# Convolutional attention over images followed by a top-two mixture-of-experts layer

A Trainium2 kernel in raw Bass, and a series of changes to it. Each change is traced through the code, then its result is given.

The kernel runs one program per engine, ordered only by semaphores, and loops over `B = 8` images. Each batch computes attention for one image while `route(prev, s)` spreads the routing of the previous image over the Vector engine's pairs: step 37 turns the `prefix` sums in `MX` into row slots and advances the per-expert counters in `run`. The routed rows are held in `xr[0]` and `xr[1]` and sent to `rows_d` by indirect DMAs counted in `s_sc[0]` and `s_sc[1]`; `xt`, the next input image, shares the bytes of `xr[1]`. After the batches, `tile_list` turns the counters into `e_list` and `r_list`. A loop of `NT` tiles then loads rows from `rows_d` and expert weights from `wall`, applies the two layers, and `combine` adds the two results for every token.

## The inputs

The reference program's inputs, by name, type and shape:

~~~text
x: float32 [8, 128, 32, 32]
L0_conv_wq: float32 [256, 128, 1, 1]
L0_conv_wk: float32 [256, 128, 3, 3]
L0_conv_wv: float32 [256, 128, 3, 3]
L0_conv_mix: float32 [8, 8]
L0_conv_wo: float32 [256, 256, 1, 1]
L0_conv_bo: float32 [256]
L0_ffn_Wr: float32 [128, 8]
L0_ffn_br: float32 [8]
L0_ffn_ln_g: float32 [8, 128]
L0_ffn_ln_b: float32 [8, 128]
L0_ffn_W1: float32 [8, 128, 512]
L0_ffn_b1: float32 [8, 512]
L0_ffn_W2: float32 [8, 512, 128]
L0_ffn_b2: float32 [8, 128]
~~~

## The kernel

This version passes the check below. Parts that the changes do not touch are left out, as marked.

~~~python
import numpy as np
import concourse.bass as bass
from concourse import mybir
from contextlib import ExitStack
B, C, IMG = 8, 128, 32
TOK = IMG * IMG
HEADS, DH = 8, 32
INNER = HEADS * DH
TAPS = 9
PAD = IMG + 2
EXP, HID = 8, 512
SCALE = DH ** -0.5
P = 128
NB = 512
QC = 4
QT = TOK // QC
KC = TOK // P
UNITS = HEADS * QC
MROW = 3 * DH
VW = INNER + 2
HK = HID // P
NTOK = B * TOK
ROW = C + 2
WROW = (2 * HID + HK, 2 * HID + 1)
NT = 2 * NTOK // NB + EXP - 1
NROWS = EXP * NTOK + 8 * NB
FILL = KC * P
MW = (KC + 1) * EXP
NRK = 53
def wait(eng, sem, count):
    if isinstance(count, int) and count <= 0:
        return
    eng.wait_ge(sem, count)
def build(nc, x, wq, wk, wv, mix, wo, bo, wr, br, ln_g, ln_b, w1, b1, w2, b2,
          pos2, rot_cos, rot_sin, rank, out):
    f32, f32r, i32, u32 = mybir.dt.float32, mybir.dt.float32r, mybir.dt.int32, mybir.dt.uint32
    ALU, ACT, AX = mybir.AluOpType, mybir.ActivationFunctionType, mybir.AxisListType.X
    x_d = x.rearrange("b c h w -> b c (h w)")
    out_d = out.rearrange("b c h w -> b c (h w)")
    mid_d = nc.dram_tensor("mid", (B, C, TOK), f32, kind="Internal").ap()
    rows_d = nc.dram_tensor("rows", (NROWS, ROW), f32, kind="Internal").ap()
    yrows_d = nc.dram_tensor("yrows", (2 * NTOK, C), f32, kind="Internal").ap()
    def f(ap):
        return ap.bitcast(f32)
    def bc(ap, shape):
        return ap.to_broadcast(shape)
    ctx = ExitStack()
    with ctx:
        attn = ExitStack()
        def sem(name):
            return ctx.enter_context(nc.semaphore(name))
        def keep(name, shape, dt):
            return ctx.enter_context(nc.sbuf_tensor(name, shape, dt))
        def a_sb(name, shape, dt):
            return attn.enter_context(nc.sbuf_tensor(name, shape, dt))
        PV = [ctx.enter_context(nc.psum_tensor(f"PV{i}", [P, NB], f32)) for i in range(2)]
        ST = [ctx.enter_context(nc.psum_tensor(f"ST{i}", [P, 2 * NB], f32)) for i in range(2)]
        MX = ctx.enter_context(nc.psum_tensor("MX", [P, 2 * NB], f32))
# ... lines 59 to 64 left out
        vec_row = keep("vec_row", [EXP, 3, C], f32)
        b1_row = keep("b1_row", [EXP * HK, P], f32)
        wr_sb = keep("wr_sb", [C, EXP], f32)
        wr_c = keep("wr_c", [C, EXP], f32)
        br_row = keep("br_row", [1, EXP], f32)
        rank_row = keep("rank_row", [1, EXP], f32)
        vec_col = keep("vec_col", [P, 3, EXP], f32)
        b1_col = keep("b1_col", [P, EXP * HK], f32)
        br_sb = keep("br_sb", [P, EXP], f32)
        rank_sb = keep("rank_sb", [P, EXP], f32)
# ... lines 75 to 90 left out
        slot = keep("slot", [P, 2 * KC], u32)
        run = keep("run", [P, EXP], f32)
        ebase = keep("ebase", [P, EXP], f32)
        xr = [keep(f"xr{i}", [P, KC, ROW], f32) for i in range(2)]
        xt = xr[1][:, :, :].rearrange("p a b -> p (a b)")[:, 0:TOK]
# ... lines 96 to 127 left out
        RAWC = C * TAPS
        raw_c = [[raw[:, (2 * w + oc) * RAWC:(2 * w + oc + 1) * RAWC] for oc in range(2)] for w in range(2)]
        raw_q = [raw[:, 4 * RAWC + oc * C:4 * RAWC + (oc + 1) * C] for oc in range(2)]
        raw_o = [raw[:, 4 * RAWC + 2 * C + oc * INNER:4 * RAWC + 2 * C + (oc + 1) * INNER] for oc in range(2)]
        def ln_x(n):
            return acc[:, 0:4, :].rearrange("p a b -> p (a b)") if isinstance(n, int) and n == 0 else src[:, 0, 0, :]
        def ln_s(n):
            return acc[:, 4:8, :].rearrange("p a b -> p (a b)") if isinstance(n, int) and n == 0 else src[:, 1, 0, :]
        rot_a = [E32[:, i, 0:NB] for i in range(2)]
        rot_s = [E32[:, i, NB:2 * NB] for i in range(2)]
        vt = [a_sb(f"vt{i}", [P, NB], f32) for i in range(2)]
        oh = Eh[:, 1, 0:4, :].rearrange("p a b -> p (a b)").rearrange("p (c t) -> p c t", c=2)
        ol = El[:, 1, 0:4, :].rearrange("p a b -> p (a b)").rearrange("p (c t) -> p c t", c=2)
        attn_end = attn.pop_all()
        attn_end.close()
        wraw = keep("wraw", [P, 2 * EXP * HID], f32)
        thr = keep("thr", [P, 2 * EXP], f32)
        jt = keep("jt", [P, NT + 1], f32)
        ltri = keep("ltri", [P, EXP, EXP], f32)
        cnt, tiles, cum, drop = (keep(n, [P, EXP], f32) for n in ("cnt", "tiles", "cum", "drop"))
        cmp = keep("cmp", [P, EXP, 2 * EXP], f32)
        cml = keep("cml", [P, EXP, EXP], f32)
        ge = keep("ge", [P, NT + 1, EXP], f32)
        gd = keep("gd", [P, NT + 1, EXP], f32)
        e_f = keep("e_f", [P, NT + 1], f32)
        r_f = keep("r_f", [P, NT + 1], f32)
        e_list = keep("e_list", [P, NT + 1], i32)
        r_list = keep("r_list", [P, NT + 1], i32)
        wall = [keep(f"wall{i}", [P, EXP, WROW[i]], f32r) for i in range(2)]
        wt = [[keep(f"wt{i}{par}", [P, WROW[i]], f32r) for par in range(2)] for i in range(2)]
        xrow = [keep(f"xrow{i}", [P, 4, ROW], f32) for i in range(4)]
        idx = [keep(f"idx{i}", [P, 4], u32) for i in range(2)]
        xnh = [keep(f"xnh{i}", [P, NB], f32r) for i in range(2)]
        xnl = [keep(f"xnl{i}", [P, NB], f32r) for i in range(2)]
        h32 = keep("h32", [P, 2, HK, NB], f32)
        hh = keep("hh", [P, 2, HK, NB], f32r)
        hl = keep("hl", [P, 2, HK, NB], f32r)
        yev = [keep(f"yev{i}", [P, NB], f32) for i in range(2)]
        yrow = [keep(f"yrow{i}", [P, 4, C], f32) for i in range(2)]
        w1raw = wraw[:, 0:EXP * HID].rearrange("p (e h) -> p e h", e=EXP)
        w2raw = wraw[:, EXP * HID:2 * EXP * HID].rearrange("p (e k d) -> p e k d", e=EXP, k=HK)
        w1h, w1l = (wall[0][:, :, i * HID:(i + 1) * HID] for i in range(2))
        w2h, w2l = (wall[1][:, :, i * HID:(i + 1) * HID] for i in range(2))
        mid_sb = wraw[:, :].rearrange("p (b t) -> p b t", b=B)
        done = f(wall[0][:, :, :]).rearrange("p e w -> p (e w)")
        y12 = [[done[:, (2 * i + c) * NB:(2 * i + c + 1) * NB].rearrange("p (i d) -> p i d", d=C) for c in range(2)] for i in range(4)]
        ob = [f(wall[1][:, :, :]).rearrange("p e w -> p (e w)")[:, i * NB:(i + 1) * NB] for i in range(4)]
        H = [ST[k // 2][:, k % 2 * NB:(k % 2 + 1) * NB] for k in range(HK)]
        Y, YT = PV[0][:, :], PV[1][:, :]
        XT = [MX[:, i * NB:(i + 1) * NB] for i in range(2)]
        s_const = sem("s_const")
        s_ones = sem("s_ones")
        s_negid = sem("s_negid")
        s_wload = sem("s_wload")
        s_tload = sem("s_tload")
# ... lines 183 to 186 left out
        s_mix = sem("s_mix")
        s_xt = sem("s_xt")
        s_mean = sem("s_mean")
        s_cent = sem("s_cent")
# ... lines 191 to 242 left out
        s_px = sem("s_px")
        s_pr = sem("s_pr")
        s_slot = sem("s_slot")
        s_xc = sem("s_xc")
        s_sc = [sem(f"s_sc{i}") for i in range(2)]
        t_load = sem("t_load")
        t_vec = sem("t_vec")
# ... lines 250 to 257 left out
        t_x = [sem(f"t_x{i}") for i in range(4)]
        t_w = [[sem(f"t_w{i}{par}") for par in range(2)] for i in range(2)]
        t_xt = sem("t_xt")
        t_xnh, t_xnl = sem("t_xnh"), sem("t_xnl")
# ... lines 262 to 282 left out
        def _(sp):
            sp.dma_start(xt, x_d[0, :, :]).then_inc(s_xt, 16)
            for w, d in enumerate((wk, wv)):
                for oc in range(2):
# ... lines 287 to 302 left out
            def stacks(b, h):
                par, c, r = h % 2, h // 4, h % 4 * DH
                if h == 0:
                    wait(sp, s_rlo, b * 8 + 6)
                wait(sp, s_st, b * 64 + 8 * h - 8)
                for row, part in enumerate((2, 3, 2)):
                    sp.dma_start(f(kst[par][row * DH:(row + 1) * DH, :]), src[r:r + DH, part, c, :]).then_inc(s_stk[par], 16)
                for row, part in enumerate((0, 0, 1)):
                    sp.dma_start(f(qst[par][row * DH:(row + 1) * DH, :]), src[r:r + DH, part, c, :]).then_inc(s_stk[par], 16)
            def store_mid(b, done):
                for hf in range(2):
                    wait(sp, s_gate, done + hf)
                    sp.dma_start(mid_d[b, :, hf * NB:(hf + 1) * NB], xg[:, hf * NB:(hf + 1) * NB]).then_inc(s_mid, 16)
            def fill(i):
                if i == 0:
                    wait(sp, s_const, 13)
                sp.dma_start(rows_d[i * FILL:(i + 1) * FILL, :].rearrange("(p r) c -> p (r c)", r=KC),
                             xr[0][:, :, :].rearrange("p a b -> p (a b)")).then_inc(s_fill, 16)
            def batch(b):
                nxt = 1 if isinstance(b, int) else (b + 1) % B
                ready = 1 if isinstance(b, int) else sp.snap(b + 1)
                x_next = x_d[nxt, :, :] if isinstance(b, int) else x_d[sp.snap(nxt), :, :]
                stacks(b, 0)
                if not isinstance(b, int):
                    store_mid(b - 1, sp.snap(b * 2 - 1))
                    wait(sp, s_mid, sp.snap(b * 32))
                    wait(sp, s_rt, sp.snap(b + 0))
                sp.dma_start(xg[:, :], x_d[b, :, :]).then_inc(s_xg, 16)
                for h in range(1, HEADS):
                    stacks(b, h)
                    if isinstance(b, int):
                        for i in range((h - 1) * 10, min(h * 10, NROWS // FILL)):
                            fill(i)
                wait(sp, s_xin, ready)
                if not isinstance(b, int):
                    for i in range(2):
                        wait(sp, s_sc[i], sp.snap(b * 16 * KC))
                sp.dma_start(xt, x_next).then_inc(s_xt, 16)
            batch(0)
            with sp.Fori(1, B) as b:
                batch(b)
            wait(sp, s_cv, 12 * B)
            sp.dma_start(w1raw, w1.rearrange("e d h -> d e h")).then_inc(t_load, 16)
            sp.dma_start(w2raw, w2.rearrange("e (k p) d -> p e k d", p=P)).then_inc(t_load, 16)
            wait(sp, s_xin, B + 1)
            store_mid(B - 1, 2 * B - 1)
            wait(sp, s_mid, 32 * B)
            def load_x(j):
                wait(sp, t_yw, j - 3)
                wait(sp, t_ix, j - 3)
                r = sp.value_load(r_list[0:1, j:j + 1], min_val=0, max_val=NROWS - NB)
                sp.dma_start(xrow[j % 4][:, :, :].rearrange("p i c -> p (i c)"),
                             rows_d[bass.ds(r, NB), :].rearrange("(p i) c -> p (i c)", i=4)).then_inc(t_x[j % 4], 16)
            def load_w(i, j):
                e = sp.value_load(e_list[0:1, j:j + 1], min_val=0, max_val=EXP - 1)
                sp.dma_start(f(wt[i][j % 2][:, :]), f(wall[i][:, :, :])[:, bass.ds(e, 1), :].rearrange("p a w -> p (a w)")
                             ).then_inc(t_w[i][j % 2], 16)
            def load_mid(b):
                sp.dma_start(mid_sb[:, b, :], mid_d[b, :, :]).then_inc(t_mid, 16)
            wait(sp, t_list, 2)
            wait(sp, t_whi, 2 * EXP)
            wait(sp, t_wlo, 2 * EXP)
# ... lines 365 to 369 left out
            for i in range(2):
                wait(sp, s_sc[i], 16 * KC * B)
            for j in range(3):
                load_x(j)
# ... lines 374 to 406 left out
        def _(pool):
# ... lines 408 to 426 left out
            nc.gpsimd.iota(code[:, :, :], [[-NTOK, 2], [-P, KC]], base=2 * NTOK, channel_multiplier=-1,
                           allow_small_or_imprecise_dtypes=True).then_inc(s_tri, 1)
            nc.gpsimd.iota(ebase[:, :], [[NTOK, EXP]], base=0, channel_multiplier=0,
                           allow_small_or_imprecise_dtypes=True).then_inc(s_tri, 1)
            def add(n, k, p):
# ... lines 432 to 450 left out
            def scatter(n, i):
                c, g = i // KC, i % KC
                nc.gpsimd.indirect_dma_start(
                    out=rows_d[:, :], out_offset=bass.IndirectOffsetOnAxis(ap=slot[:, i:i + 1], axis=0),
                    in_=xr[c][:, g, :], in_offset=None).then_inc(s_sc[c], 16)
            def pair(n0, prev=None, part=None):
                for k in range(2 * QC):
# ... lines 458 to 467 left out
            def batch(b):
                for g in range(8):
                    rotate(b, g)
                if isinstance(b, int):
                    with pool.Fori(0, HEADS // 2) as hp:
                        pair(b * UNITS + hp * 8)
                else:
                    for hp in range(HEADS // 2):
                        pair(b * UNITS + hp * 8, b - 1, hp)
# ... lines 477 to 522 left out
        SB = 4
        @block.tensor
        def _(pe):
# ... lines 526 to 539 left out
            def prepare(n, k):
# ... lines 541 to 545 left out
                if k == 2:
                    wait(pe, s_xt, (n + 1) * 16)
                if k == 3:
                    wait(pe, s_cent, n * 2 + 1)
# ... lines 550 to 566 left out
            def prepared(n, k):
                if k in (2, 3):
                    wait(pe, s_cent, n * 2 + k - 1)
                if k == 4:
                    wait(pe, s_rsq, n * 10 + 1)
                if k == 5:
                    wait(pe, s_xn, n * 3 + 1)
# ... lines 574 to 612 left out
            def route_in(n):
                wait(pe, s_gate, n * 2 + 2)
                for j in range(KC):
                    last = nc.tensor.transpose(MX[:, j * P:(j + 1) * P], xg[:, j * P:(j + 1) * P], ident[:, :])
                last.then_inc(s_rx, 1)
                for j in range(KC):
                    last = mm(PV[0][:, j * EXP:(j + 1) * EXP], xg[:, j * P:(j + 1) * P], wr_c[:, :], True, True)
                last.then_inc(s_rt, 1)
            def prefix(n, red=None):
                wait(pe, s_mk, n + 1)
                if red is None:
                    wait(pe, s_xr, n + 1)
                else:
                    wait(pe, s_red, red)
                mm(MX[:, 0:MW], tri[:, :], mask[:, :], True, False)
                for i in range(1, KC + 1):
                    last = mm(MX[:, i * EXP:MW], ones_sq[:, :], mask[:, 0:MW - i * EXP], False, i == KC)
                last.then_inc(s_px, 1)
# ... lines 631 to 637 left out
            def max_scores(n, k, p, head=None):
                st, q, _ = par_of(k)
                if p == 0:
                    wait(pe, s_mrow, n)
                    if q == 0:
                        wait(pe, s_stk[st], head)
                else:
                    wait(pe, s_red, 2 * n + 1)
                for i in range(2):
                    last = mm(MX[:, i * NB:(i + 1) * NB], qst[st][0:MROW, q * QT + p * P:q * QT + (p + 1) * P],
                              kst[st][0:MROW, i * NB:(i + 1) * NB], True, True)
                last.then_inc(s_mx, 1)
# ... lines 650 to 674 left out
                    last = mm(PV[p][:, 0:VW], hi, vh[:, jc, :], False, jc == KC - 1)
                if KC - 1 in jcs:
                    last.then_inc(s_pv, 1)
            def pair(n0, stk_next, last=False, b=None, split=None, route=None):
                if split is not None:
                    wait(pe, s_vlo, split)
                for k in range(2 * QC):
                    n = n0 + k
                    head = stk_next[(k + 2) // QC] if (k + 2) % QC == 0 else None
                    for p in range(2):
                        values(n, k, p, range(0, 2))
                        if p == 0 and not (last and k == 7):
                            max_row(n + 1, k + 1)
                        if last and p == 1:
                            if 2 <= k <= 6:
                                prepare(b + 1, k)
                        if route is not None and k == 1 and p == 1:
                            prefix(route, 2 * n + 5)
                        values(n, k, p, range(2, 4))
                        if not (last and k == 7):
                            scores(n + 1, k + 1, p)
                        if not (last and k >= 6):
                            if last and p == 1:
                                prepared(b + 1, k)
                            if route is not None and k == 1 and p == 1:
                                wait(pe, s_pr, route + 2)
                            max_scores(n + 2, k + 2, p, head)
                        values(n, k, p, range(4, KC))
            def batch(b):
                prev = None if isinstance(b, int) else b - 1
                n = b * UNITS
                for g in range(4):
                    conv(b, g)
                if prev is not None:
                    out_transpose(prev, 0)
                conv(b, 4)
                if prev is not None:
                    out_project(prev, 0)
                    out_transpose(prev, 1)
                conv(b, 5)
                conv(b, 6)
                if prev is not None:
                    out_project(prev, 1)
                conv(b, 7)
                conv(b, 8)
                if prev is not None:
                    route_in(prev)
                conv(b, 9)
                if prev is not None:
                    wait(pe, s_xr, b + 0)
                max_scores(n, 0, 0, b * 384 + 96)
                if prev is not None:
                    wait(pe, s_lg, b + 0)
                v_transpose(b, 0)
                conv(b, 10, range(0, 5))
                max_scores(n, 0, 1)
                conv(b, 10, range(5, TAPS))
                v_transpose(b, 1)
                max_row(n, 0)
                conv(b, 11, range(0, 5))
                max_scores(n + 1, 1, 0)
                scores(n, 0, 0)
                conv(b, 11, range(5, TAPS))
                v_transpose(b, 2)
                max_scores(n + 1, 1, 1)
                v_transpose(b, 3)
                scores(n, 0, 1)
                def heads_next(hp):
                    return [None, b * 384 + hp * 96 + 96, b * 384 + hp * 96 + 192]
                if prev is None:
                    with pe.Fori(0, HEADS // 2 - 1) as hp:
                        pair(n + hp * 8, heads_next(hp), split=b * 4 + 4)
                else:
                    for hp in range(HEADS // 2 - 1):
                        pair(n + hp * 8, heads_next(hp), split=b * 4 + 4, route=prev if hp == 1 else None)
                pair(n + UNITS - 8, [None, b * 384 + 384, None], True, b)
            pe.wait_ge(s_const, 10)
# ... lines 752 to 765 left out
            for i in range(3):
                nc.tensor.transpose(PV[1][:, i * EXP:(i + 1) * EXP], vec_row[:, i, :], ident[0:EXP, 0:EXP])
            nc.tensor.transpose(PV[1][:, 32:64], b1_row[:, :], ident[0:EXP * HK, 0:EXP * HK])
            mm(PV[1][:, 64:64 + EXP], ones_row[:, :], br_row[:, :], True, True)
            mm(PV[1][:, 96:96 + EXP], mean_w[:, :], wr_sb[:, :], True, True)
# ... lines 771 to 775 left out
            def bias_through(experts):
                for e in experts:
                    for k in range(HK):
                        c = e * HK + k
                        last = mm(ST[1][:, c:c + 1], w1raw[:, e, k * P:(k + 1) * P], vec_col[:, 1, e:e + 1], True, True)
                last.then_inc(t_lnb, 1)
            def x_transpose(j):
                wait(pe, t_x[j % 4], 16 * (j // 4 + 1))
                wait(pe, t_xnl, j - 1)
                for i in range(4):
                    last = nc.tensor.transpose(XT[j % 2][:, i * P:(i + 1) * P], xrow[j % 4][:, i, 0:C], ident[:, :])
                last.then_inc(t_xt, 1)
            def hidden(j):
                w = wt[0][j % 2]
                wait(pe, t_w[0][j % 2], 16 * (j // 2 + 1))
                wait(pe, t_xnl, j + 1)
                for k in range(HK):
                    wait(pe, t_gl, 4 * j - 3 + k)
                    split3(H[k], w[:, k * P:(k + 1) * P], w[:, HID + k * P:HID + (k + 1) * P],
                           xnh[j % 2][:, :], xnl[j % 2][:, :], True, True).then_inc(t_h, 1)
            def y_transpose(j):
# ... lines 797 to 801 left out
            def project(j):
                w = wt[1][j % 2]
                wait(pe, t_w[1][j % 2], 16 * (j // 2 + 1))
                wait(pe, t_ye, j)
                for k in range(HK):
                    if k % 2 == 0:
                        wait(pe, t_hl, 2 * j + k // 2 + 1)
                    last = split3(Y, w[:, k * P:(k + 1) * P], w[:, HID + k * P:HID + (k + 1) * P],
                                  hh[:, j % 2, k, :], hl[:, j % 2, k, :], k == 0, k == HK - 1)
                last.then_inc(t_y, 1)
            def combine(t):
                wait(pe, t_c[t % 4], 32 * (t // 4 + 1))
                wait(pe, t_ob, t - 1)
                for i in range(4):
                    o = XT[t % 2][:, i * P:(i + 1) * P]
                    mm(o, y12[t % 4][0][:, i, :], ident[:, :], True, False)
                    last = mm(o, y12[t % 4][1][:, i, :], ident[:, :], False, True)
                last.then_inc(t_cs, 1)
            out_transpose(B - 1, 0)
            pe.wait_ge(t_load, 32)
            bias_through(range(0, 2))
            out_project(B - 1, 0)
            out_transpose(B - 1, 1)
            bias_through(range(2, 5))
            out_project(B - 1, 1)
            bias_through(range(5, EXP))
            route_in(B - 1)
            prefix(B - 1)
            pe.wait_ge(s_pr, B + 1)
            pe.wait_ge(t_colv, 2)
            x_transpose(0)
            x_transpose(1)
            hidden(0)
            for j in range(NT):
                if j + 2 < NT:
                    x_transpose(j + 2)
                if j + 1 < NT:
                    hidden(j + 1)
                if j > 0:
                    y_transpose(j - 1)
                project(j)
            y_transpose(NT - 1)
            for t in range(2 * B):
                combine(t)
        @block.scalar
        def _(act):
            def copy(o, i, func=ACT.Copy, **kw):
                return nc.scalar.activation(o, i, func, **kw)
            act.wait_ge(s_const, 10)
            copy(negid[:, :], ident[:, :], scale=-1.0).then_inc(s_negid, 1)
            act.wait_ge(s_tri, 1)
            copy(tri[:, :], vt[0][:, 0:P]).then_inc(s_trir, 1)
            def weights(gs):
                for g in gs:
# ... lines 856 to 876 left out
                wait(act, s_wo, n * 2 + hf + 1)
                if hf == 1:
                    wait(act, s_gate, n * 2 + 1)
                copy(eg[:, :], MX[:, NB:2 * NB], ACT.Exp, bias=nbo[:, 0:1], scale=-1.0).then_inc(s_eg, 1)
            def v_copy(b, g):
                wait(act, s_cv, b * 12 + 8 + g + 1)
                if g >= 2:
                    wait(act, s_vT, b * 4 + g - 1)
                copy(vt[g % 2][:, :], conv_bank(g)).then_inc(s_vt, 1)
            def v_hi(b, g):
                c, hf = g // 2, g % 2
                wait(act, s_vT, b * 4 + g + 1)
                copy(vh[:, 4 * hf:4 * hf + 4, c * P:(c + 1) * P],
                     PV[g % 2][:, :].rearrange("p (j o) -> p j o", o=P)).then_inc(s_vhi, 1)
            def row_copy(n, k):
                st, q, _ = par_of(k)
                wait(act, s_mt, n + 1)
                copy(qst[st][MROW:MROW + 1, q * QT:(q + 1) * QT], MX[MROW:MROW + 1, 0:QT]).then_inc(s_mrow, 1)
            def exps(n, k, p):
                wait(act, s_st, 2 * n + p + 1)
                copy(Eh[:, k % 2, 4 * p:4 * p + 4, :].rearrange("p a b -> p (a b)"), ST[p][:, :], ACT.Exp, scale=SCALE)
                wait(act, s_lo, 2 * n + p - 1)
                copy(E32[:, p, :], ST[p][:, :], ACT.Exp, scale=SCALE).then_inc(s_ex, 1)
            def row_transposed(n):
                wait(act, s_rx, n + 1)
                wait(act, s_xt, 16 * n + 32)
                wait(act, s_fill, 16 * (NROWS // FILL))
                copy(xr[0][:, :, 0:C], MX[:, :].rearrange("p (a c) -> p a c", c=C)).then_inc(s_xr, 1)
            def row_norm(n, g):
                wait(act, s_fac, n + 1)
                copy(xr[0][:, g, 0:C], xr[0][:, g, 0:C], ACT.Identity, bias=shift[:, g:g + 1],
                     scale=ny[:, KC + g:KC + g + 1]).then_inc(s_nx, 1)
            def second_exp(n):
                wait(act, s_rd, n + 1)
                copy(r_e[:, :], r_d[:, :], ACT.Exp).then_inc(s_re, 1)
            def pair(n0, last=False, b=None, route=None):
                for k in range(2 * QC):
                    if not (last and k == 7):
                        row_copy(n0 + k + 1, k + 1)
                        for p in range(2):
                            exps(n0 + k + 1, k + 1, p)
                        if last and k == 3:
                            square(b + 1)
                    else:
                        input_hi(b + 1)
                    if route is not None:
                        if k == 0:
                            second_exp(route)
                        if k in (1, 2):
                            for g in range(4 * k - 4, 4 * k):
                                row_norm(route, g)
            def batch(b):
                prev = None if isinstance(b, int) else b - 1
                rot_hi(b, 0)
                if prev is not None:
                    out_hi(prev, 0)
                for g in range(1, 4):
                    rot_hi(b, g)
                if prev is not None:
                    gate_exp(prev, 0)
                    out_hi(prev, 1)
                rot_hi(b, 4)
                rot_hi(b, 5)
                if prev is not None:
                    gate_exp(prev, 1)
                rot_hi(b, 6)
                rot_hi(b, 7)
                v_copy(b, 0)
                if prev is not None:
                    row_transposed(prev)
                v_copy(b, 1)
                v_hi(b, 0)
                v_copy(b, 2)
                v_hi(b, 1)
                row_copy(b * UNITS, 0)
                exps(b * UNITS, 0, 0)
                v_copy(b, 3)
                v_hi(b, 2)
                v_hi(b, 3)
                exps(b * UNITS, 0, 1)
                if prev is None:
                    with act.Fori(0, HEADS // 2 - 1) as hp:
                        pair(b * UNITS + hp * 8)
                else:
                    for hp in range(HEADS // 2 - 1):
                        pair(b * UNITS + hp * 8, route=prev if hp == 1 else None)
                pair(b * UNITS + UNITS - 8, True, b)
            square(0)
# ... lines 965 to 982 left out
            def gelus(j):
                i = j % 2
                for k in range(HK):
                    wait(act, t_h, 4 * j + k + 1)
                    if k == 0:
                        wait(act, t_hl, 2 * j - 2)
                        wait(act, t_y, j - 1)
                    copy(h32[:, i, k, :], H[k], ACT.Gelu, bias=f(wt[0][i][:, 2 * HID + k:2 * HID + k + 1])).then_inc(t_gl, 1)
                    if k == 2:
                        wait(act, t_gl, 4 * j + 2)
                        copy(hh[:, i, 0:2, :].rearrange("p a b -> p (a b)"),
                             h32[:, i, 0:2, :].rearrange("p a b -> p (a b)")).then_inc(t_hh, 1)
            def y_out(j):
                wait(act, t_y, j + 1)
                wait(act, t_yt, j - 1)
                copy(yev[j % 2][:, :], Y, ACT.Identity, bias=f(wt[1][j % 2][:, 2 * HID:2 * HID + 1])).then_inc(t_ye, 1)
            out_hi(B - 1, 0)
            act.wait_ge(t_load, 32)
# ... lines 1001 to 1022 left out
        def _(dve):
# ... lines 1024 to 1114 left out
            def each(v):
                return v.rearrange("p (o e) -> p o e", o=1).to_broadcast([P, KC, EXP])
# ... lines 1117 to 1120 left out
            def route(n, s):
# ... lines 1122 to 1170 left out
                    tt(r_o1[all3], r_c[all3], over(r_m[:, 1, :]), ALU.is_equal).then_inc(s_rk, 1)
                if s == 27:
                    wait(dve, s_rk, base + 36)
                    stt(r_l2[all3], r_o1[all3], -3.0e38, lg[all3], ALU.mult, ALU.add).then_inc(s_rk, 1)
                if s == 28:
                    wait(dve, s_rk, base + 37)
                    nc.vector.tensor_reduce(r_m[:, 2, :], r_l2[all3], AX, ALU.max).then_inc(s_rk, 1)
                if s == 29:
                    wait(dve, s_rk, base + 38)
                    tt(r_d[:, :], r_m[:, 2, :], r_m[:, 0, :], ALU.subtract).then_inc(s_rd, 1)
                    tt(r_c[all3], r_l2[all3], over(r_m[:, 2, :]), ALU.is_equal).then_inc(s_rk, 1)
                if s == 30:
                    wait(dve, s_rk, base + 39)
                    tt(r_c[all3], r_c[all3], each(rank_sb[:, :]), ALU.mult).then_inc(s_rk, 1)
                if s == 31:
                    wait(dve, s_rk, base + 40)
                    nc.vector.tensor_reduce(r_m[:, 3, :], r_c[all3], AX, ALU.max).then_inc(s_rk, 1)
                if s == 32:
                    wait(dve, s_rk, base + 41)
                    tt(r_o2[all3], r_c[all3], over(r_m[:, 3, :]), ALU.is_equal).then_inc(s_rk, 1)
                if s == 33:
                    wait(dve, s_rk, base + 42)
                    tt(mask[:, 0:KC * EXP].rearrange("p (a e) -> p a e", e=EXP), r_o1[all3], r_o2[all3], ALU.add).then_inc(s_mk, 1)
                if s == 37:
                    wait(dve, s_px, n + 1)
                    wait(dve, s_pr, n + 1)
                    tt(r_sl[all3], MX[:, 0:KC * EXP].rearrange("p (a e) -> p a e", e=EXP), each(run[:, :]), ALU.add).then_inc(s_rk, 1)
                    wait(dve, s_rk, base + 43)
                    tt(run[:, :], run[:, :], MX[:, KC * EXP:MW], ALU.add).then_inc(s_pr, 1)
                if s == 38:
                    wait(dve, s_re, n + 1)
                    ts(r_s[:, :], r_e[:, :], 1.0, None, ALU.add).then_inc(s_rk, 1)
                if s == 39:
                    wait(dve, s_rk, base + 44)
                    nc.vector.reciprocal(xr[0][:, :, C + 1], r_s[:, :]).then_inc(s_rk, 1)
                if s == 40:
                    wait(dve, s_rk, base + 45)
                    tt(xr[1][:, :, C + 1], r_e[:, :], xr[0][:, :, C + 1], ALU.mult).then_inc(s_rk, 1)
                    nc.vector.tensor_copy(xr[0][:, :, C], code[:, 0, :]).then_inc(s_rk, 1)
                    nc.vector.tensor_copy(xr[1][:, :, C], code[:, 1, :]).then_inc(s_rk, 1)
                if s == 41:
                    wait(dve, s_rk, base + 48)
                    ts(code[:, :, :], code[:, :, :], float(-TOK), None, ALU.add).then_inc(s_rk, 1)
                    tt(r_c[all3], r_o1[all3], r_sl[all3], ALU.mult).then_inc(s_rk, 1)
                if s == 42:
                    wait(dve, s_rk, base + 50)
                    nc.vector.tensor_reduce(slotf[:, 0, :], r_c[all3], AX, ALU.add).then_inc(s_rk, 1)
                    tt(r_l2[all3], r_o2[all3], r_sl[all3], ALU.mult).then_inc(s_rk, 1)
                if s == 43:
                    wait(dve, s_rk, base + 52)
                    nc.vector.tensor_reduce(slotf[:, 1, :], r_l2[all3], AX, ALU.add).then_inc(s_rk, 1)
# ... lines 1222 to 1224 left out
            def pair(n0, h0, last=False, b=None, prev=None, slots=None):
                for k in range(2 * QC):
                    n, head = n0 + k, h0 + k // QC
                    for p in range(2):
# ... lines 1229 to 1236 left out
                        if slots is not None:
                            route(prev, slots + 4 * k + 2 * p)
                        if not (last and k == 7):
                            exp_lo(n + 1, k + 1, p)
                        if slots is not None:
                            route(prev, slots + 4 * k + 2 * p + 1)
                        if last and 2 <= k <= 6 and p == 0:
                            prepare(b + 1, k)
            def batch(b):
                prev = None if isinstance(b, int) else b - 1
                n = b * UNITS
                rotate(b, 0)
                for g in range(1, 4):
                    rotate(b, g)
                    rot_lo(b, g - 1)
                    if g == 1 and prev is not None:
                        out_lo(prev, 0)
                rot_lo(b, 3)
                rotate(b, 4)
                if prev is not None:
                    gate(prev, 0)
                    out_lo(prev, 1)
                rot_lo(b, 4)
                rotate(b, 5)
                rot_lo(b, 5)
                rotate(b, 6)
                if prev is not None:
                    gate(prev, 1)
                rot_lo(b, 6)
                rotate(b, 7)
                rot_lo(b, 7)
                if prev is not None:
                    logits(prev)
                take_max(n, 0, 0)
                v_lo(b, 0)
                take_max(n, 0, 1)
                v_lo(b, 1)
                if prev is not None:
                    wait(dve, s_tr, prev * 4 + 4)
                    nc.vector.memset(acc[:, :, :], 0.0)
                take_max(n + 1, 1, 0)
                exp_lo(n, 0, 0)
                v_lo(b, 2)
                v_lo(b, 3)
                take_max(n + 1, 1, 1)
                exp_lo(n, 0, 1)
                if prev is None:
                    with dve.Fori(0, HEADS // 2 - 1) as hp:
                        pair(n + hp * 8, hp * 2)
                else:
                    for hp in range(HEADS // 2 - 1):
                        pair(n + hp * 8, hp * 2, prev=prev, slots=32 * hp if hp < 2 else None)
                pair(n + UNITS - 8, HEADS - 2, True, b)
            prepare(0, 2)
            prepare(0, 3)
            prepare(0, 4)
            weights(range(0, 2))
            prepare(0, 5)
            prepare(0, 6)
            dve.wait_ge(s_tload, 16 * 5)
            prepare(0, 7)
            weights(range(2, 6))
            input_lo(0)
            weights(range(6, len(setup)))
            dve.wait_ge(s_mixp, 1)
            nc.vector.tensor_copy(mix_sb[:, :], PV[0][:, 0:HEADS * HEADS]).then_inc(s_mix, 1)
            ts(nbo[:, :], bo_sb[:, 1:2], -1.0, None, ALU.mult).then_inc(s_mix, 1)
            dve.wait_ge(s_xin, 1)
            nc.vector.memset(acc[:, :, :], 0.0).then_inc(s_nrm, 2)
            dve.wait_ge(t_col, 1)
            nc.vector.tensor_copy(vec_col[:, :, :].rearrange("p a e -> p (a e)"), PV[1][:, 0:3 * EXP])
            nc.vector.tensor_copy(br_sb[:, :], PV[1][:, 64:64 + EXP])
            dve.wait_ge(s_tri, 3)
            nc.vector.tensor_copy(run[:, :], ebase[:, :]).then_inc(s_pr, 1)
            tt(wr_c[:, :], wr_sb[:, :], PV[1][:, 96:96 + EXP], ALU.subtract)
            nc.vector.tensor_copy(rank_sb[:, :], PV[1][:, 80:80 + EXP])
            nc.vector.tensor_copy(b1_col[:, :], PV[1][:, 32:64]).then_inc(t_colv, 1)
            batch(0)
            with dve.Fori(1, B) as b:
                batch(b)
            def weights_lo(experts):
                for e in experts:
                    dve.wait_ge(t_whi, 2 * e + 2)
                    stt(w1l[:, e, :], w1raw[:, e, :], vec_col[:, 0, e:e + 1], f(w1h[:, e, :]),
                        ALU.mult, ALU.subtract).then_inc(t_wlo, 1)
                    tt(w2l[:, e, :], w2raw[:, e, :, :].rearrange("p k d -> p (k d)"), f(w2h[:, e, :]),
                       ALU.subtract).then_inc(t_wlo, 1)
            def tile_list():
                dve.wait_ge(t_cst, 4)
                dve.wait_ge(s_pr, B + 1)
                def link(i, instruction):
                    instruction.then_inc(t_lk, 1)
                    dve.wait_ge(t_lk, i)
                def rows(v, m, n):
                    return v.rearrange("p (o n) -> p o n", o=1).to_broadcast([P, m, n])
                def cols(v, m, n):
                    return v.rearrange("p (m o) -> p m o", o=1).to_broadcast([P, m, n])
                link(1, tt(cnt[:, :], run[:, :], ebase[:, :], ALU.subtract))
                link(2, tt(cmp[all3], cols(cnt[:, :], EXP, 2 * EXP), rows(thr[:, :], EXP, 2 * EXP), ALU.is_gt))
                link(3, nc.vector.tensor_reduce(tiles[:, :], cmp[all3], AX, ALU.add))
                link(4, tt(cml[all3], ltri[all3], rows(tiles[:, :], EXP, EXP), ALU.mult))
                link(5, nc.vector.tensor_reduce(cum[:, :], cml[all3], AX, ALU.add))
                link(6, ts(drop[:, :], tiles[:, :], float(-NB), float(NTOK), ALU.mult, ALU.add))
                link(7, tt(ge[all3], cols(jt[:, :], NT + 1, EXP), rows(cum[:, :], NT + 1, EXP), ALU.is_ge))
                link(8, tt(gd[all3], ge[all3], rows(drop[:, :], NT + 1, EXP), ALU.mult))
                link(9, nc.vector.tensor_reduce(e_f[:, :], ge[all3], AX, ALU.add))
                ts(e_list[:, :], e_f[:, :], float(EXP - 1), None, ALU.min).then_inc(t_list, 1)
                link(10, nc.vector.tensor_reduce(r_f[:, :], gd[all3], AX, ALU.add))
                stt(r_list[:, :], jt[:, :], float(NB), r_f[:, :], ALU.mult, ALU.add).then_inc(t_list, 1)
            def split2(j):
                wait(dve, t_xnh, j + 1)
                tt(xnl[j % 2][:, :], XT[j % 2], f(xnh[j % 2][:, :]), ALU.subtract).then_inc(t_xnl, 1)
            def gelu_lo(j, half):
                i = j % 2
                low, exact, high = (t[:, i, 2 * half:2 * half + 2, :].rearrange("p a b -> p (a b)") for t in (hl, h32, hh))
# ... lines 1352 to 1379 left out
            for s in range(1, 45):
                route(B - 1, s)
            tile_list()
            dve.wait_ge(t_lnb, 3)
            tt(b1_col[:, :], ST[1][:, 0:EXP * HK], b1_col[:, :], ALU.add).then_inc(t_colv, 1)
            dve.wait_ge(t_colv, 2)
            nc.vector.tensor_copy(f(wall[0][:, :, 2 * HID:2 * HID + HK]), b1_col[:, :].rearrange("p (e k) -> p e k", k=HK))
            nc.vector.tensor_copy(f(wall[1][:, :, 2 * HID:2 * HID + 1]), vec_col[:, 2, :].rearrange("p (e o) -> p e o", o=1)).then_inc(t_colv, 1)
            weights_lo(range(2, EXP))
            split2(0)
# ... lines 1390 to 1404 left out
_INS = ["x", "L0_conv_wq", "L0_conv_wk", "L0_conv_wv", "L0_conv_mix", "L0_conv_wo", "L0_conv_bo",
        "L0_ffn_Wr", "L0_ffn_br", "L0_ffn_ln_g", "L0_ffn_ln_b", "L0_ffn_W1", "L0_ffn_b1", "L0_ffn_W2", "L0_ffn_b2"]
def position_tables():
# ... lines 1408 to 1425 left out
    return [np.ascontiguousarray(t, dtype=one) for t in (
        pos2, np.tile(cos, (P // DH, 1)), np.tile(sin * sign, (P // DH, 1)), rank)]
def kernel(**inputs):
# ... lines 1429 to 1433 left out
    def give(name, a):
        arrays[name] = a
        args.append(nc.dram_tensor(name, a.shape, _mybir.dt.from_np(a.dtype), kind="ExternalInput").ap())
# ... lines 1437 to 1440 left out
    args.append(nc.dram_tensor("out_0_dram", (B, C, IMG, IMG), _mybir.dt.float32, kind="ExternalOutput").ap())
# ... lines 1442 to 1445 left out
~~~

## The check

Each version is built for the chip and then run in the instruction-level simulator with its race detector on. The run must end, and the outputs must be finite and agree with the reference within bounds. A version can fail by a data race (a PSUM bank conflict among them), a semaphore race, a deadlock, NaN or inf, wrong values, a read of memory that it has not written, or a refusal by the build. The simulator fills memory that was never written with NaN and refuses most reads of bytes that still belong to an earlier tile.

## Change 1, to the kernel above

~~~diff
--- before.py
+++ after.py
@@ -697,7 +697,7 @@
                             if last and p == 1:
                                 prepared(b + 1, k)
                             if route is not None and k == 1 and p == 1:
-                                wait(pe, s_pr, route + 2)
+                                wait(pe, s_pr, route + 1)
                             max_scores(n + 2, k + 2, p, head)
                         values(n, k, p, range(4, KC))
             def batch(b):
~~~

In `pair` on the tensor engine, the wait on `s_pr` between `prefix` and the next `max_scores` is lowered from `route + 2` to `route + 1`. Two things are to be checked: whether `s_pr` reaches the awaited count only after step 37 of `route` has finished reading `MX`, and whether the update of `run` adds the totals that `prefix` left in `MX[:, KC * EXP:MW]`.

The setup copy `nc.vector.tensor_copy(run[:, :], ebase[:, :]).then_inc(s_pr, 1)` gives `s_pr` its first increment, and step 37 adds one per batch, on its second instruction. Before step 37 of batch `route`, batches 0 to `route - 1` have brought the count to `route + 1`. So `wait(pe, s_pr, route + 1)` is met before either read of `MX` in step 37.

Inside `max_scores(n + 2, k + 2, p, head)` the wait `wait(pe, s_red, 2 * n + 1)` comes to the caller's `2 * n + 5`, the number that `prefix(route, 2 * n + 5)` has already awaited. The tensor engine can therefore go on to two matmuls that overwrite `MX` columns 0 to 1023.

In step 37 the only wait of the Vector engine on the tensor engine is `wait(dve, s_px, n + 1)`, which follows `prefix` alone; its wait on `s_pr` is met by its own earlier updates. It reads `MX[:, 0:64]`, then the totals in columns 64 to 71, from the bank that the first score matmul writes. The Trainium skill, "PSUM — Partial Sum Buffer", states that two engines on one bank and quadrant at the same time collide; nothing orders these two, and the totals may already be scores.

Verdict: it fails with a data race.

Result: the version failed with a data race.

~~~text
PsumBankConflict: PSUM bank conflict (core 0): DVE READ(MX) and the earlier PE WRITE(MX) both use PSUM bank 6, partitions 0-31, and nothing orders them: the earlier instruction is PE instruction #3248 and engine DVE is only synchronized with PE instructions through #3237. Two engines may not access one 2048-byte PSUM bank within the same 32-partition quadrant at the same time, reads included and whether or not their bytes overlap (here partitions 0-127 on PE and 0-127 on DVE): the bank is one single-ported RAM per partition and the hardware does not arbitrate. On trn2 the NEFF runs to completion and NRT reports TRAINIUM_NC_ERROR_TYPE_PSUM_COLLISION (NRT_EXEC_COMPLETED_WITH_ERR, code 1004), a colliding read can return corrupted data and a colliding Activation or DVE write is mostly dropped; measured for every pairing of a PE write, an Activation read or write and a DVE read or write in one block, clean across quadrants and across banks. Order the two with a semaphore wait, or put them on different banks. (neuron-cc's scheduler fences such pairs, in a pass concourse does not run; Tile serializes the accesses to each PSUM bank.)
[cut]
~~~

## Change 2, to the kernel above

This one passes the check and is taken as given; some later changes start from it.

~~~diff
--- before.py
+++ after.py
@@ -335,8 +335,7 @@
                             fill(i)
                 wait(sp, s_xin, ready)
                 if not isinstance(b, int):
-                    for i in range(2):
-                        wait(sp, s_sc[i], sp.snap(b * 16 * KC))
+                    wait(sp, s_sc[1], sp.snap(b * 16 * KC))
                 sp.dma_start(xt, x_next).then_inc(s_xt, 16)
             batch(0)
             with sp.Fori(1, B) as b:
@@ -697,7 +696,7 @@
                             if last and p == 1:
                                 prepared(b + 1, k)
                             if route is not None and k == 1 and p == 1:
-                                wait(pe, s_pr, route + 2)
+                                wait(pe, s_pr, route + 1)
                             max_scores(n + 2, k + 2, p, head)
                         values(n, k, p, range(4, KC))
             def batch(b):
@@ -827,7 +826,7 @@
             bias_through(range(5, EXP))
             route_in(B - 1)
             prefix(B - 1)
-            pe.wait_ge(s_pr, B + 1)
+            pe.wait_ge(s_pr, B)
             pe.wait_ge(t_colv, 2)
             x_transpose(0)
             x_transpose(1)
@@ -1193,7 +1192,7 @@
                     tt(mask[:, 0:KC * EXP].rearrange("p (a e) -> p a e", e=EXP), r_o1[all3], r_o2[all3], ALU.add).then_inc(s_mk, 1)
                 if s == 37:
                     wait(dve, s_px, n + 1)
-                    wait(dve, s_pr, n + 1)
+                    wait(dve, s_pr, n)
                     tt(r_sl[all3], MX[:, 0:KC * EXP].rearrange("p (a e) -> p a e", e=EXP), each(run[:, :]), ALU.add).then_inc(s_rk, 1)
                     wait(dve, s_rk, base + 43)
                     tt(run[:, :], run[:, :], MX[:, KC * EXP:MW], ALU.add).then_inc(s_pr, 1)
@@ -1307,7 +1306,7 @@
             nc.vector.tensor_copy(vec_col[:, :, :].rearrange("p a e -> p (a e)"), PV[1][:, 0:3 * EXP])
             nc.vector.tensor_copy(br_sb[:, :], PV[1][:, 64:64 + EXP])
             dve.wait_ge(s_tri, 3)
-            nc.vector.tensor_copy(run[:, :], ebase[:, :]).then_inc(s_pr, 1)
+            nc.vector.tensor_copy(run[:, :], ebase[:, :])
             tt(wr_c[:, :], wr_sb[:, :], PV[1][:, 96:96 + EXP], ALU.subtract)
             nc.vector.tensor_copy(rank_sb[:, :], PV[1][:, 80:80 + EXP])
             nc.vector.tensor_copy(b1_col[:, :], PV[1][:, 32:64]).then_inc(t_colv, 1)
@@ -1323,7 +1322,7 @@
                        ALU.subtract).then_inc(t_wlo, 1)
             def tile_list():
                 dve.wait_ge(t_cst, 4)
-                dve.wait_ge(s_pr, B + 1)
+                dve.wait_ge(s_pr, B)
                 def link(i, instruction):
                     instruction.then_inc(t_lk, 1)
                     dve.wait_ge(t_lk, i)
~~~

## Change 3, on top of change 2

~~~diff
--- before.py
+++ after.py
@@ -21,7 +21,7 @@
 HK = HID // P
 NTOK = B * TOK
 ROW = C + 2
-WROW = (2 * HID + HK, 2 * HID + 1)
+WROW = 2 * HID + 8
 NT = 2 * NTOK // NB + EXP - 1
 NROWS = EXP * NTOK + 8 * NB
 FILL = KC * P
@@ -153,8 +153,8 @@
         r_f = keep("r_f", [P, NT + 1], f32)
         e_list = keep("e_list", [P, NT + 1], i32)
         r_list = keep("r_list", [P, NT + 1], i32)
-        wall = [keep(f"wall{i}", [P, EXP, WROW[i]], f32r) for i in range(2)]
-        wt = [[keep(f"wt{i}{par}", [P, WROW[i]], f32r) for par in range(2)] for i in range(2)]
+        wall = [keep(f"wall{i}", [P, EXP, WROW], f32r) for i in range(2)]
+        wt = [[keep(f"wt{i}{par}", [P, WROW], f32r) for par in range(2)] for i in range(2)]
         xrow = [keep(f"xrow{i}", [P, 4, ROW], f32) for i in range(4)]
         idx = [keep(f"idx{i}", [P, 4], u32) for i in range(2)]
         xnh = [keep(f"xnh{i}", [P, NB], f32r) for i in range(2)]
@@ -898,7 +898,7 @@
                 copy(E32[:, p, :], ST[p][:, :], ACT.Exp, scale=SCALE).then_inc(s_ex, 1)
             def row_transposed(n):
                 wait(act, s_rx, n + 1)
-                wait(act, s_xt, 16 * n + 32)
+                wait(act, s_sc[0], 16 * KC * n)
                 wait(act, s_fill, 16 * (NROWS // FILL))
                 copy(xr[0][:, :, 0:C], MX[:, :].rearrange("p (a c) -> p a c", c=C)).then_inc(s_xr, 1)
             def row_norm(n, g):
~~~

`WROW` becomes one width, `2 * HID + 8`, for every `wall` and `wt` buffer, and `row_transposed` waits on `s_sc[0]` instead of `s_xt`. Two things are to be checked: whether `16 * KC * n` on `s_sc[0]` covers every scatter that reads `xr[0]` before its overwrite, and whether every column of `wall` that `load_w` copies has been written by then.

Each `scatter` adds 16 to `s_sc[c]`, and `c, g = i // KC, i % KC` gives `xr[0]` eight of them per batch. At `row_transposed(n)` batches 0 to `n - 1` have been sent, so `16 * KC * n` = 128n is the full sum of their increments. The overwrite of `xr[0]` is covered.

Each expert's row in `wall` is now 1032 columns wide. In the version it starts from, `wall[0]` ended at column 1027 and `wall[1]` at 1024, and the diff adds no writer: weight halves fill 0 to 1023, and bias copies fill `2 * HID:2 * HID + HK` and `2 * HID:2 * HID + 1`. The views `y12` serve `combine`, after the tile loop. Columns 1028 to 1031 of `wall[0]` still hold bytes of attention buffers released by `attn_end.close()`.

`load_w` copies the entire row, so it reads those four columns, and seven in `wall[1]`. The `wall[0]` copy is consumed first, by `hidden(0)` before `project(0)`. A chip would be unharmed, because no consumer uses the padding.

Verdict: it reads memory that it has not written, or goes out of bounds.

Result: the version read memory that it had not written, or went out of bounds.

~~~text
RuntimeError: Attempt to read data for sbuf tensor wall0 (id: 97) accessed memory that's potentially conflicting with
  - kst1 (line 55, 
~~~

## Change 4, to the kernel above

~~~diff
--- before.py
+++ after.py
@@ -899,7 +899,7 @@
                 copy(E32[:, p, :], ST[p][:, :], ACT.Exp, scale=SCALE).then_inc(s_ex, 1)
             def row_transposed(n):
                 wait(act, s_rx, n + 1)
-                wait(act, s_xt, 16 * n + 32)
+                wait(act, s_sc[0], 16 * KC * n)
                 wait(act, s_fill, 16 * (NROWS // FILL))
                 copy(xr[0][:, :, 0:C], MX[:, :].rearrange("p (a c) -> p a c", c=C)).then_inc(s_xr, 1)
             def row_norm(n, g):
~~~

`row_transposed` now waits for `s_sc[0]` to reach `16 * KC * n` where it waited for `s_xt` to reach `16 * n + 32`. Two things are to be checked: whether that count covers every earlier scatter that reads `xr[0]` before the copy overwrites it, and whether later writes to `xr[1]` remain ordered after the load and last reads of `xt`, which shares its bytes.

Each `scatter` adds 16 to `s_sc[c]`, and `c, g = i // KC, i % KC` gives `xr[0]` eight per batch. At `row_transposed(n)` batches 0 to `n - 1` have been scattered: 8n transfers, 128n increments, exactly `16 * KC * n`. Batch `n`'s own scatters send rows that this copy has yet to produce, so they cannot fill the count. For `n` = 0 the count is zero and nothing was sent.

One load before the batches and one in each bring `s_xt` to 16n + 32 in batch `n`. The tensor engine awaits that number itself: `prepare(n + 1, 2)`, in the last pair of batch `n`, holds `wait(pe, s_xt, (n + 1) * 16)`. Then come `route_in(n)`, `s_rx`, the copy, `s_xr`, `prefix`, `s_px` and step 37; step 40 writes `xr[1]` after these. The writer of the other columns of `xr[1]` is in lines left out, but its rows also start from `route_in(n)`.

Image `n + 1` is prepared at the end of batch `n`. The Trainium skill, "TensorE: Matmul & The Clock Gate", makes the Scalar queue strict FIFO, and step 38 waits for `s_re` from the Scalar engine, which has awaited the Vector reads of `xt` through `s_cent` in `square(n + 1)`. The reads of `xt` are over.

Verdict: it passes the check.

Result: the version passed the check.

## Change 5, on top of change 2

~~~diff
--- before.py
+++ after.py
@@ -826,7 +826,7 @@
             bias_through(range(5, EXP))
             route_in(B - 1)
             prefix(B - 1)
-            pe.wait_ge(s_pr, B)
+            pe.wait_ge(s_pr, B + 1)
             pe.wait_ge(t_colv, 2)
             x_transpose(0)
             x_transpose(1)
@@ -898,7 +898,7 @@
                 copy(E32[:, p, :], ST[p][:, :], ACT.Exp, scale=SCALE).then_inc(s_ex, 1)
             def row_transposed(n):
                 wait(act, s_rx, n + 1)
-                wait(act, s_xt, 16 * n + 32)
+                wait(act, s_sc[0], 16 * KC * n)
                 wait(act, s_fill, 16 * (NROWS // FILL))
                 copy(xr[0][:, :, 0:C], MX[:, :].rearrange("p (a c) -> p a c", c=C)).then_inc(s_xr, 1)
             def row_norm(n, g):
~~~

The tensor engine's wait on `s_pr` after the last `prefix` goes from `B` to `B + 1`, and `row_transposed` waits on `s_sc[0]` instead of `s_xt`. Two things are to be checked: whether `16 * KC * n` covers all earlier scatters that read `xr[0]`, and whether the increments of `s_pr` over the whole kernel reach the count that the tensor engine awaits.

Each `scatter` from `xr[0]` adds 16 to `s_sc[0]`, and `c, g = i // KC, i % KC` assigns `xr[0]` eight per batch. Batches 0 to `n - 1` give 8n transfers, so `16 * KC * n` = 128n is their complete sum, and `row_transposed(n)` overwrites `xr[0]` after all of them.

In the version it starts from, the setup copy into `run` carries no increment, so `s_pr` grows in step 37 only. Inside the Vector loop, `b` runs from 1 to 7 and step 37 falls once in each trip, for batches 0 to 6: seven increments. The closing `for s in range(1, 45):` with `route(B - 1, s)` adds the eighth. The tensor engine asks for `B + 1` = 9.

After step 37 of the last batch the Vector engine passes `dve.wait_ge(s_pr, B)` with 8 and goes on to `split2(0)`, which needs `XT[0]`. For tile 0 `x_transpose(0)` fills that, and it stands behind `pe.wait_ge(s_pr, B + 1)`. `t_xt` stays at 0, the high part for `t_xnh` is never taken, and no engine can move.

Verdict: it deadlocks.

Result: the version deadlocked.

~~~text
DeadlockException: Deadlock detected!
simulate(): machine quiescent with 25 timeline(s) still parked — deadlock:
  core 0 I-11894: parked on SemWait { wait: SyncWait { sync_type: semaphore, id: 190, ant_name: Some("t_xt"), wait_mode: sem_ge_imm, wait_value: Some(1), wait_reg: None }, receive_overhead_ns: 8 }
  core 0 I-11896: parked on DeviceAcquire { device: Engine { engine: Activation, component: WAIT_STAGE }, role: OTHER, parts: DeviceParts { mask: 65535, mode: 0 } }
  core 0 I-11898: parked on DeviceAcquire { device: Engine { engine: Activation, component: WAIT_STAGE }, role: OTHER, parts: DeviceParts { mask: 65535, mode: 0 } }
  core 0 I-11900: parked on DeviceAcquire { device: Engine { engine: Activation, component: WAIT_STAGE }, role: OTHER, parts: DeviceParts { mask: 65535, mode: 0 } }
[cut]
~~~

## Change 6, on top of change 2

~~~diff
--- before.py
+++ after.py
@@ -335,7 +335,8 @@
                             fill(i)
                 wait(sp, s_xin, ready)
                 if not isinstance(b, int):
-                    wait(sp, s_sc[1], sp.snap(b * 16 * KC))
+                    for i in range(2):
+                        wait(sp, s_sc[i], sp.snap(b * 16 * KC))
                 sp.dma_start(xt, x_next).then_inc(s_xt, 16)
             batch(0)
             with sp.Fori(1, B) as b:
@@ -898,7 +899,7 @@
                 copy(E32[:, p, :], ST[p][:, :], ACT.Exp, scale=SCALE).then_inc(s_ex, 1)
             def row_transposed(n):
                 wait(act, s_rx, n + 1)
-                wait(act, s_xt, 16 * n + 32)
+                wait(act, s_sc[0], 16 * KC * n)
                 wait(act, s_fill, 16 * (NROWS // FILL))
                 copy(xr[0][:, :, 0:C], MX[:, :].rearrange("p (a c) -> p a c", c=C)).then_inc(s_xr, 1)
             def row_norm(n, g):
~~~

The sync engine again waits on both `s_sc[0]` and `s_sc[1]` before reloading `xt`, and `row_transposed` waits on `s_sc[0]` at `16 * KC * n` instead of on `s_xt`. Two things are to be checked: whether that count covers every earlier scatter that reads `xr[0]`, and whether writes to `xr[1]` for the routed rows still follow the load and last reads of `xt`.

Every `scatter` adds 16 to `s_sc[c]`, with `c, g = i // KC, i % KC`, so eight per batch leave from `xr[0]`. `row_transposed(n)` comes when batches 0 to `n - 1` have been scattered: 8 × 16 × n = 128n, which is `16 * KC * n`. Scatters of batch `n` need the rows that this copy writes, so every increment in the sum belongs to an earlier transfer, and the full sum means each has landed.

For `xr[1]`, the sync engine loads `xt` in batch `n` once `s_xin` and, from batch 1 on, both scatter counts allow it, and `s_xt` becomes 16n + 32. `prepare(n + 1, 2)` on the tensor engine waits for exactly that through `wait(pe, s_xt, (n + 1) * 16)`, and `route_in(n)` follows in its program. Its `s_rx` releases the copy, the tensor engine awaits `s_xr` before `prefix`, and `s_px` releases step 37, three steps before step 40 writes `xr[1]`. The other columns of `xr[1]` are written in lines left out, from rows that also start from `route_in(n)`.

Reads of `xt` for image `n + 1` come in the last pair of batch `n`. Matmuls complete in order, and the tensor engine awaits the Vector reads of `xt` through `s_cent` in `prepared(n + 1, k)`, ahead of `s_px`.

Verdict: it passes the check.

Result: the version passed the check.

## Change 7, on top of change 2

~~~diff
--- before.py
+++ after.py
@@ -898,7 +898,7 @@
                 copy(E32[:, p, :], ST[p][:, :], ACT.Exp, scale=SCALE).then_inc(s_ex, 1)
             def row_transposed(n):
                 wait(act, s_rx, n + 1)
-                wait(act, s_xt, 16 * n + 32)
+                wait(act, s_sc[0], 16 * KC * n)
                 wait(act, s_fill, 16 * (NROWS // FILL))
                 copy(xr[0][:, :, 0:C], MX[:, :].rearrange("p (a c) -> p a c", c=C)).then_inc(s_xr, 1)
             def row_norm(n, g):
~~~

`row_transposed` now waits for `s_sc[0]` to reach `16 * KC * n` instead of waiting on `s_xt`, while the sync engine's wait before the `xt` load stays on `s_sc[1]` alone. Two things are to be checked: whether writes to `xr[1]` still follow its earlier scatters and the last reads of `xt`, and whether the awaited count covers every earlier scatter that reads `xr[0]`.

In batch `n` ≥ 1 the sync engine runs `wait(sp, s_sc[1], sp.snap(b * 16 * KC))`, so 128n: eight scatters from `xr[1]`, 16 increments each, for the batches 0 to `n - 1`. Then it loads `xt`, bytes of `xr[1]`, and `s_xt` reaches 16n + 32. `wait(pe, s_xt, (n + 1) * 16)` in `prepare(n + 1, 2)` awaits that number in the last pair of batch `n`, ahead of `route_in(n)`.

From there `s_rx` leads to the copy, `s_xr` to `prefix`, `s_px` to step 37, and step 40 writes `xr[1]` behind them. The other columns of `xr[1]` are written in lines left out, from rows that also start from `route_in(n)`. Image `n + 1` is prepared from `xt` in that last pair too: tensor work precedes `s_px`, Scalar work precedes the `s_re` that step 38 awaits, and the Vector reads of `xt` are awaited by the tensor engine through `s_cent` in `prepared(n + 1, k)`, ahead of `s_px`.

`xr[0]` has eight scatters per batch by `c, g = i // KC, i % KC`, all on `s_sc[0]`. `16 * KC * n` is 128n, their full sum over batches 0 to `n - 1`; batch `n` cannot contribute before its rows exist. The overwrite follows every earlier scatter directly.

Verdict: it passes the check.

Result: the version passed the check.
